# Half-partition indirect gathers for the unpicked embedding rows, their semaphore thresholds, and the order of first-layer dense matmuls in the last tile

A Trainium2 kernel in raw Bass, reviewed for correctness before it was run.

## The reference

~~~python
import numpy as np
import jax
import jax.numpy as jnp
def _softmax(x, axis=-1):
    return jax.nn.softmax(x, axis=axis)
def _gelu(x):
    return jax.nn.gelu(x, approximate=True)
def _silu(x):
    return jax.nn.silu(x)
def _sigmoid(x):
    return jax.nn.sigmoid(x)
def _layernorm(x, axis=-1, eps=1e-05):
    m = jnp.mean(x, axis=axis, keepdims=True)
    v = jnp.var(x, axis=axis, keepdims=True)
    return (x - m) / jnp.sqrt(v + eps)
def _scatter_add(tgt, idx, src, axis=0):
    return tgt.at[idx].add(src)
def _segment_sum(src, seg, n):
    return jax.ops.segment_sum(src, seg, n)
kernel_name = 'mk_dlrm_tower_d1_rec_r8_e0dba3'
def setup_inputs(seed: int=0):
    np.random.seed(seed)
    _w = jnp.asarray
    def _rec_inputs():
        import jax
        import jax.numpy as jnp
        _tk = jax.random.key(seed)
        ids = jnp.stack([jax.random.randint(jax.random.fold_in(_tk, 200 + f), (512,), 0, v, jnp.int32) for f, v in enumerate([125000, 1000, 1250, 1250, 12500, 1000, 1250, 12500, 1000, 12500, 1250, 12500, 12500, 12500, 12500, 12500, 12500, 1000, 1000, 1000, 1000, 1000, 1000, 1000, 1000, 1000])], axis=1)
        tbl_0 = 0.05 * jax.random.normal(jax.random.fold_in(_tk, 500 + 0), (125000, 128), jnp.float32)
        tbl_1 = 0.05 * jax.random.normal(jax.random.fold_in(_tk, 500 + 1), (1000, 128), jnp.float32)
        tbl_2 = 0.05 * jax.random.normal(jax.random.fold_in(_tk, 500 + 2), (1250, 128), jnp.float32)
        tbl_3 = 0.05 * jax.random.normal(jax.random.fold_in(_tk, 500 + 3), (1250, 128), jnp.float32)
        tbl_4 = 0.05 * jax.random.normal(jax.random.fold_in(_tk, 500 + 4), (12500, 128), jnp.float32)
        tbl_5 = 0.05 * jax.random.normal(jax.random.fold_in(_tk, 500 + 5), (1000, 128), jnp.float32)
        tbl_6 = 0.05 * jax.random.normal(jax.random.fold_in(_tk, 500 + 6), (1250, 128), jnp.float32)
        tbl_7 = 0.05 * jax.random.normal(jax.random.fold_in(_tk, 500 + 7), (12500, 128), jnp.float32)
        tbl_8 = 0.05 * jax.random.normal(jax.random.fold_in(_tk, 500 + 8), (1000, 128), jnp.float32)
        tbl_9 = 0.05 * jax.random.normal(jax.random.fold_in(_tk, 500 + 9), (12500, 128), jnp.float32)
        tbl_10 = 0.05 * jax.random.normal(jax.random.fold_in(_tk, 500 + 10), (1250, 128), jnp.float32)
        tbl_11 = 0.05 * jax.random.normal(jax.random.fold_in(_tk, 500 + 11), (12500, 128), jnp.float32)
        tbl_12 = 0.05 * jax.random.normal(jax.random.fold_in(_tk, 500 + 12), (12500, 128), jnp.float32)
        tbl_13 = 0.05 * jax.random.normal(jax.random.fold_in(_tk, 500 + 13), (12500, 128), jnp.float32)
        tbl_14 = 0.05 * jax.random.normal(jax.random.fold_in(_tk, 500 + 14), (12500, 128), jnp.float32)
        tbl_15 = 0.05 * jax.random.normal(jax.random.fold_in(_tk, 500 + 15), (12500, 128), jnp.float32)
        tbl_16 = 0.05 * jax.random.normal(jax.random.fold_in(_tk, 500 + 16), (12500, 128), jnp.float32)
        tbl_17 = 0.05 * jax.random.normal(jax.random.fold_in(_tk, 500 + 17), (1000, 128), jnp.float32)
        tbl_18 = 0.05 * jax.random.normal(jax.random.fold_in(_tk, 500 + 18), (1000, 128), jnp.float32)
        tbl_19 = 0.05 * jax.random.normal(jax.random.fold_in(_tk, 500 + 19), (1000, 128), jnp.float32)
        tbl_20 = 0.05 * jax.random.normal(jax.random.fold_in(_tk, 500 + 20), (1000, 128), jnp.float32)
        tbl_21 = 0.05 * jax.random.normal(jax.random.fold_in(_tk, 500 + 21), (1000, 128), jnp.float32)
        tbl_22 = 0.05 * jax.random.normal(jax.random.fold_in(_tk, 500 + 22), (1000, 128), jnp.float32)
        tbl_23 = 0.05 * jax.random.normal(jax.random.fold_in(_tk, 500 + 23), (1000, 128), jnp.float32)
        tbl_24 = 0.05 * jax.random.normal(jax.random.fold_in(_tk, 500 + 24), (1000, 128), jnp.float32)
        tbl_25 = 0.05 * jax.random.normal(jax.random.fold_in(_tk, 500 + 25), (1000, 128), jnp.float32)
        _rk = jax.random.fold_in(_tk, 7)
        r_dense_features = -0.000520686 + 1.00062 * jax.random.normal(jax.random.fold_in(_rk, 101), (512, 128), jnp.float32)
        W_top1 = 0.0405887 * jax.random.normal(jax.random.fold_in(_tk, 801), (607, 512), jnp.float32)
        W_top2 = 0.0441942 * jax.random.normal(jax.random.fold_in(_tk, 802), (512, 256), jnp.float32)
        W_top3 = 0.0625 * jax.random.normal(jax.random.fold_in(_tk, 803), (256, 1), jnp.float32)
        b_top1 = jnp.zeros((512,), jnp.float32)
        b_top2 = jnp.zeros((256,), jnp.float32)
        return (r_dense_features, ids, tbl_0, tbl_1, tbl_2, tbl_3, tbl_4, tbl_5, tbl_6, tbl_7, tbl_8, tbl_9, tbl_10, tbl_11, tbl_12, tbl_13, tbl_14, tbl_15, tbl_16, tbl_17, tbl_18, tbl_19, tbl_20, tbl_21, tbl_22, tbl_23, tbl_24, tbl_25, W_top1, b_top1, W_top2, b_top2, W_top3)
    r_dense_features, ids, tbl_0, tbl_1, tbl_2, tbl_3, tbl_4, tbl_5, tbl_6, tbl_7, tbl_8, tbl_9, tbl_10, tbl_11, tbl_12, tbl_13, tbl_14, tbl_15, tbl_16, tbl_17, tbl_18, tbl_19, tbl_20, tbl_21, tbl_22, tbl_23, tbl_24, tbl_25, W_top1, b_top1, W_top2, b_top2, W_top3 = _rec_inputs()
    def _L0_rec_setup():
        import jax, jax.numpy as jnp
        import numpy as np
        B, F, D = (2048, 26, 128)
        key = jax.random.key(seed)
        k1, k2 = jax.random.split(key)
        dense_features = jax.random.normal(k1, (B, D), dtype=jnp.float32)
        sparse_values = jax.random.normal(k2, (B, F, D), dtype=jnp.float32)
        return {'dense_features': dense_features, 'sparse_values': sparse_values}
    _L0_rec_all = _L0_rec_setup()
    _L0_rec_in = {k: v for k, v in _L0_rec_all.items() if k in ()}
    del _L0_rec_all
    return {'r_dense_features': r_dense_features, 'ids': ids, 'tbl_0': tbl_0, 'tbl_1': tbl_1, 'tbl_2': tbl_2, 'tbl_3': tbl_3, 'tbl_4': tbl_4, 'tbl_5': tbl_5, 'tbl_6': tbl_6, 'tbl_7': tbl_7, 'tbl_8': tbl_8, 'tbl_9': tbl_9, 'tbl_10': tbl_10, 'tbl_11': tbl_11, 'tbl_12': tbl_12, 'tbl_13': tbl_13, 'tbl_14': tbl_14, 'tbl_15': tbl_15, 'tbl_16': tbl_16, 'tbl_17': tbl_17, 'tbl_18': tbl_18, 'tbl_19': tbl_19, 'tbl_20': tbl_20, 'tbl_21': tbl_21, 'tbl_22': tbl_22, 'tbl_23': tbl_23, 'tbl_24': tbl_24, 'tbl_25': tbl_25, 'W_top1': W_top1, 'b_top1': b_top1, 'W_top2': W_top2, 'b_top2': b_top2, 'W_top3': W_top3}
def reference(r_dense_features, ids, tbl_0, tbl_1, tbl_2, tbl_3, tbl_4, tbl_5, tbl_6, tbl_7, tbl_8, tbl_9, tbl_10, tbl_11, tbl_12, tbl_13, tbl_14, tbl_15, tbl_16, tbl_17, tbl_18, tbl_19, tbl_20, tbl_21, tbl_22, tbl_23, tbl_24, tbl_25, W_top1, b_top1, W_top2, b_top2, W_top3):
    import jax
    import jax.numpy as jnp
    def _L0_rec_ref(dense_features, sparse_values):
        import jax, jax.numpy as jnp
        import numpy as np
        B, F, D = (2048, 26, 128)
        sd = jnp.einsum('bfd,bd->bf', sparse_values, dense_features)
        ss = jnp.einsum('bfd,bgd->bfg', sparse_values, sparse_values)
        iu, ju = jnp.triu_indices(F, k=1)
        pairs = ss[:, iu, ju]
        return jnp.concatenate([dense_features, sd, pairs], axis=1)
    e = jnp.stack([tbl_0[ids[:, 0]], tbl_1[ids[:, 1]], tbl_2[ids[:, 2]], tbl_3[ids[:, 3]], tbl_4[ids[:, 4]], tbl_5[ids[:, 5]], tbl_6[ids[:, 6]], tbl_7[ids[:, 7]], tbl_8[ids[:, 8]], tbl_9[ids[:, 9]], tbl_10[ids[:, 10]], tbl_11[ids[:, 11]], tbl_12[ids[:, 12]], tbl_13[ids[:, 13]], tbl_14[ids[:, 14]], tbl_15[ids[:, 15]], tbl_16[ids[:, 16]], tbl_17[ids[:, 17]], tbl_18[ids[:, 18]], tbl_19[ids[:, 19]], tbl_20[ids[:, 20]], tbl_21[ids[:, 21]], tbl_22[ids[:, 22]], tbl_23[ids[:, 23]], tbl_24[ids[:, 24]], tbl_25[ids[:, 25]]], axis=1)
    z = _L0_rec_ref(r_dense_features, e)
    z = z.reshape(z.shape[0], -1)
    h = jnp.concatenate([z, r_dense_features], axis=1)
    h = jnp.maximum(h @ W_top1 + b_top1, 0.0)
    h = jnp.maximum(h @ W_top2 + b_top2, 0.0)
    y = h @ W_top3
    return y
_drawn_inputs = setup_inputs
def setup_inputs(seed=0):
    import zlib
    import numpy as np
    out = dict(_drawn_inputs(seed))
    spreads = {'b_top1': (0.0, 0.1), 'b_top2': (0.0, 0.1)}
    factors = {}
    for name, (base, spread) in spreads.items():
        noise = np.random.default_rng([zlib.crc32(name.encode()), seed]).standard_normal(out[name].shape)
        drawn = base * np.exp(spread * noise) if base else spread * noise
        out[name] = jnp.asarray(drawn.astype(out[name].dtype))
    for name, factor in factors.items():
        out[name] = (out[name] * factor).astype(out[name].dtype)
    return out
~~~

## The kernel before

This version passed the check below.

~~~python
from contextlib import ExitStack
import numpy as np
import concourse.bass as bass
from concourse import mybir
F32 = mybir.dt.float32
BF16 = mybir.dt.bfloat16
F16 = mybir.dt.float16
I32 = mybir.dt.int32
U32 = mybir.dt.uint32
ALU = mybir.AluOpType
ACT = mybir.ActivationFunctionType
P = 128
PER_BANK = 4
QUADRANT = 32
GROUPS = P // QUADRANT
def build_dlrm_tower(nc, dense, ids, tables, w_top1, b_top1, w_top2, b_top2, w_top3, out):
    B, D = dense.shape
    F = ids.shape[1]
    H1, H2 = w_top2.shape
    TILES = B // P
    PICKED = 7
    SLOTS = F + 1
    ROWS = SLOTS - PICKED
    LOTS = -(-ROWS // PER_BANK)
    QUADS = P // GROUPS
    PER_GRAM_BANK = QUADS // 2
    COLUMNS = SLOTS - 1
    PAIRS = SLOTS * (SLOTS - 1) // 2
    CHUNKS = -(-PAIRS // P)
    M1, M2 = H1 // P, H2 // P
    LAST = TILES - 1
    PAIRS0 = D
    DENSE1 = PAIRS0 + PAIRS
    VECTORS = M1 + 2 * M2
    picked = tables[F - PICKED:]
    CELLS = 8
    TABLE_P = picked[0].shape[0] // CELLS
    TABLE_BUFS = 3
    assert D == P and B == TILES * P and CHUNKS == 3 and M1 == 4 and M2 == 2 and B == 512
    assert w_top1.shape[0] == DENSE1 + D
    assert all(t.shape[0] == TABLE_P * CELLS <= 2048 for t in picked) and TABLE_P <= P
    def lot(k):
        return range(PER_BANK * k, min(PER_BANK * (k + 1), ROWS))
    pair_place = [sum(COLUMNS - k for k in range(c)) for c in range(COLUMNS)]
    chunk_rows = [min(P, PAIRS - P * c) for c in range(CHUNKS)]
    BATCHES = -(-COLUMNS // GROUPS)
    batch_columns = [range(GROUPS * k, min(GROUPS * (k + 1), COLUMNS)) for k in range(BATCHES)]
    chunk_batches = [1 + max(k for k in range(BATCHES) if pair_place[batch_columns[k][0]] < P * (c + 1))
                     for c in range(CHUNKS)]
    early = [list(range(LOTS * x // (PICKED - 1), LOTS * (x + 1) // (PICKED - 1))) for x in range(PICKED - 1)] + [[]]
    dense_v = dense.rearrange("(p t) d -> p t d", t=TILES)
    ids_v = ids.rearrange("(p t) f -> p t f", t=TILES)
    out_v = out.rearrange("(p t) o -> p (t o)", t=TILES)
    with ExitStack() as ctx:
        def sb(name, shape, dt=F32):
            return ctx.enter_context(nc.sbuf_tensor(name, shape, dt))
        def ps(name, shape):
            return ctx.enter_context(nc.psum_tensor(name, shape, F32))
        def sem(name):
            return ctx.enter_context(nc.semaphore(name))
        ident = sb("ident", [P, P])
        index = sb("index", [P, TILES, F], I32)
        rows = sb("rows", [P, TILES, ROWS, D])
        feat = sb("feat", [P, TILES, P, SLOTS + 1])
        dense_t = sb("dense_t", [P, TILES, P])
        picked_ids = sb("picked_ids", [P, TILES, PICKED])
        id_rows = sb("id_rows", [PICKED, B], F16)
        spread = sb("spread", [PICKED, PICKED, TABLE_P], F16)
        row_number = sb("row_number", [TABLE_P, CELLS])
        id_wide = sb("id_wide", [TABLE_P, 2, B], F16)
        one_hot = sb("one_hot", [TABLE_P, 2, CELLS, B], BF16)
        table = sb("table", [TABLE_P, TABLE_BUFS, CELLS * D])
        beyond = sb("beyond", [TABLE_P, CELLS * D])
        high = sb("high", [TABLE_P, 2, CELLS * D], BF16)
        mid = sb("mid", [TABLE_P, 2, CELLS * D], BF16)
        low = sb("low", [TABLE_P, 2, CELLS * D], BF16)
        gram = sb("gram", [P, COLUMNS, QUADS])
        pairs = sb("pairs", [QUADS, GROUPS, PAIRS])
        pairs_t = sb("pairs_t", [P, CHUNKS, P])
        h1 = sb("h1", [P, M1, P])
        h2 = sb("h2", [P, M2, P])
        w1_pairs = sb("w1_pairs", [P, CHUNKS, H1])
        w1_dense2 = sb("w1_dense2", [P, 2, H1])
        w1_dense = sb("w1_dense", [P, H1])
        w2 = sb("w2", [P, M1, H2])
        vectors = sb("vectors", [VECTORS, P])
        columns = sb("columns", [P, VECTORS])
        scores = sb("scores", [P, TILES])
        turned = [ps(f"turned{i}", [P, PER_BANK, P]) for i in range(2)]
        product = [ps(f"product{i}", [P, PER_GRAM_BANK, QUADRANT]) for i in range(2)]
        quad = [ps(f"quad{i}", [P, PER_BANK, GROUPS, QUADRANT]) for i in range(2)]
        late = ps("late", [P, 512])
        first = ps("first", [P, 512])
        id_wide_ps = [late, first]
        looked_up = [quad[i][:].rearrange("p a j s -> p (a j s)") for i in range(2)]
        pairs_ps = [product[0][:, 0:4, :].rearrange("p a b -> p (a b)"),
                    product[1][:, 0:4, :].rearrange("p a b -> p (a b)"), late[:, 0:P]]
        h1_ps = [[first[:, P * m:P * (m + 1)] for m in range(M1)]] * LAST + [
            [first[:, 0:P], first[:, P:2 * P], turned[1][:, 0, :], turned[1][:, 1, :]]]
        h1_starts = [(0,)] * LAST + [(0, 2)]
        h2_ps = [[late[:, P * m:P * (m + 1)] for m in range(M2)]] * LAST + [
            [late[:, 0:P], product[1][:, 0:4, :].rearrange("p a b -> p (a b)")]]
        h2_starts = [(0,)] * LAST + [(0, 1)]
        score_ps = late[:, 0:1]
        index_loaded = sem("index_loaded")
        dense_loaded = sem("dense_loaded")
        table_loaded = [sem(f"table_loaded{x}") for x in range(PICKED)]
        lot_gathered = [[sem(f"lot_gathered{t}_{k}") for k in range(LOTS)] for t in range(TILES)]
        w1_pairs_loaded = sem("w1_pairs_loaded")
        w1_dense_loaded = sem("w1_dense_loaded")
        w2_loaded = sem("w2_loaded")
        vectors_loaded = sem("vectors_loaded")
        ident_zeroed = sem("ident_zeroed")
        ident_ready = sem("ident_ready")
        row_number_ready = sem("row_number_ready")
        picked_ids_ready = sem("picked_ids_ready")
        id_rows_made = sem("id_rows_made")
        id_rows_kept = sem("id_rows_kept")
        spread_ready = sem("spread_ready")
        id_wide_made = sem("id_wide_made")
        id_wide_kept = sem("id_wide_kept")
        one_hot_made = sem("one_hot_made")
        high_made = sem("high_made")
        beyond_made = sem("beyond_made")
        mid_made = sem("mid_made")
        low_made = sem("low_made")
        looked_up_made = sem("looked_up_made")
        looked_up_kept = sem("looked_up_kept")
        w1_summed = sem("w1_summed")
        product_zeroed = sem("product_zeroed")
        columns_turned = sem("columns_turned")
        columns_ready = sem("columns_ready")
        lot_turned = sem("lot_turned")
        lot_even_kept = sem("lot_even_kept")
        lot_odd_kept = sem("lot_odd_kept")
        product_made = sem("product_made")
        product0_kept = sem("product0_kept")
        product1_kept = sem("product1_kept")
        quads_turned = sem("quads_turned")
        quads_even_kept = sem("quads_even_kept")
        quads_odd_kept = sem("quads_odd_kept")
        pairs_turned = sem("pairs_turned")
        pairs_even_kept = sem("pairs_even_kept")
        pairs_odd_kept = sem("pairs_odd_kept")
        h1_made = sem("h1_made")
        h1_kept = sem("h1_kept")
        h1_top_kept = sem("h1_top_kept")
        h2_made = sem("h2_made")
        h2_kept = sem("h2_kept")
        h2_top_kept = sem("h2_top_kept")
        score_made = sem("score_made")
        score_kept = sem("score_kept")
        stored = sem("stored")
        block = ctx.enter_context(nc.Block())
        EVEN, ODD = (LOTS + 1) // 2, LOTS // 2
        EVEN_B, ODD_B = (BATCHES + 1) // 2, BATCHES // 2
        EVEN_C, ODD_C = (CHUNKS + 1) // 2, CHUNKS // 2
        def keep_lot(copy, tile, k):
            s = lot(k)
            return copy(feat[:, tile, :, s[0]:s[-1] + 1].rearrange("d b s -> d s b"),
                        turned[k % 2][:, 0:len(s), :])
        def keep_product(copy, k):
            q = slice(PER_GRAM_BANK * k, PER_GRAM_BANK * (k + 1))
            return copy(gram[:, :, q].rearrange("p c q -> p q c"), product[k][:, :, 0:COLUMNS])
        def keep_batch(copy, k):
            for i, c in enumerate(batch_columns[k]):
                last = copy(pairs[:, :, pair_place[c]:pair_place[c] + COLUMNS - c],
                            quad[k % 2][QUADS * i:QUADS * (i + 1), k // 2, :, c + 1:SLOTS])
            return last
        def load_table(eng, x):
            eng.dma_start(table[:, x % TABLE_BUFS, :],
                          picked[x].rearrange("(p c) d -> p (c d)", c=CELLS)).then_inc(table_loaded[x], 16)
        @block.sync
        def _(sp):
            sp.dma_start(index[:], ids_v).then_inc(index_loaded, 16)
            load_table(sp, 1)
            load_table(sp, 2)
            sp.dma_start(rows[:, :, 0, :], dense_v).then_inc(dense_loaded, 16)
            at = 0
            for v, m in [(b_top1, M1), (b_top2, M2), (w_top3, M2)]:
                flat = v.rearrange("n o -> (n o)") if len(v.shape) == 2 else v
                sp.dma_start(vectors[at:at + m, :],
                             flat.rearrange("(m p) -> m p", m=m)).then_inc(vectors_loaded, 16)
                at += m
            for x in range(TABLE_BUFS, PICKED):
                sp.wait_ge(beyond_made, x - TABLE_BUFS + 1)
                load_table(sp, x)
            for c, row in enumerate([0, DENSE1]):
                sp.dma_start(w1_dense2[:, c, :], w_top1[row:row + D, :]).then_inc(w1_dense_loaded, 16)
            sp.dma_start(w2[:], w_top2.rearrange("(c p) n -> p c n", p=P)).then_inc(w2_loaded, 16)
            for c, n in enumerate(chunk_rows):
                row = PAIRS0 + P * c
                sp.dma_start(w1_pairs[0:n, c, :], w_top1[row:row + n, :]).then_inc(w1_pairs_loaded, 16)
            sp.wait_ge(score_kept, TILES)
            sp.dma_start(out_v, scores[:]).then_inc(stored, 16)
            sp.wait_ge(stored, 16)
        @block.gpsimd
        def _(pool):
            pool.wait_ge(ident_zeroed, 1)
            nc.gpsimd.affine_select(out=ident[:], in_=ident[:], compare_op=ALU.not_equal, fill=1.0, base=0,
                                    pattern=[[-1, P]], channel_multiplier=1).then_inc(ident_ready, 1)
            nc.gpsimd.iota(row_number[:], pattern=[[1, CELLS]], base=0, channel_multiplier=CELLS,
                           allow_small_or_imprecise_dtypes=True).then_inc(row_number_ready, 1)
            pool.wait_ge(index_loaded, 16)
            for tile in range(TILES):
                for s in range(1, ROWS):
                    nc.gpsimd.indirect_dma_start(
                        out=rows[:, tile, s, :], out_offset=None, in_=tables[s - 1],
                        in_offset=bass.IndirectOffsetOnAxis(ap=index[:, tile, s - 1:s].bitcast(U32), axis=0),
                    ).then_inc(lot_gathered[tile][s // PER_BANK], 16)
        @block.tensor
        def _(pe):
            pe.wait_ge(ident_ready, 1)
            pe.wait_ge(picked_ids_ready, 1)
            for tile in range(TILES):
                mm = pe.transpose(late[0:PICKED, P * tile:P * (tile + 1)], picked_ids[:, tile, :], ident[:])
            mm.then_inc(id_rows_made, 1)
            def widen(x):
                if x >= 2:
                    pe.wait_ge(id_wide_kept, x - 1)
                pe.matmul(id_wide_ps[x % 2][0:TABLE_P, :], spread[:, x, :], id_rows[:],
                          start=True, stop=True).then_inc(id_wide_made, 1)
            def look_up(x):
                if x >= 2:
                    pe.wait_ge(looked_up_kept, x - 1)
                for n, (part, made) in enumerate([(high, high_made), (mid, mid_made), (low, low_made)]):
                    pe.wait_ge(made, x + 1)
                    for c in range(CELLS):
                        if n == 0:
                            pe.wait_ge(one_hot_made, CELLS * x + c + 1)
                        mm = pe.matmul(looked_up[x % 2], part[:, x % 2, D * c:D * (c + 1)],
                                       one_hot[:, x % 2, c, :], start=(n == 0 and c == 0),
                                       stop=(n == 2 and c == CELLS - 1))
                mm.then_inc(looked_up_made, 1)
            def turn_lot(tile, k):
                if tile == 0 and k == 0:
                    pe.wait_ge(dense_loaded, 16)
                pe.wait_ge(lot_gathered[tile][k], 16 * len([s for s in lot(k) if s > 0]))
                if k % 2:
                    pe.wait_ge(lot_odd_kept, ODD * tile + k // 2)
                else:
                    pe.wait_ge(lot_even_kept, EVEN * tile + k // 2)
                for s in lot(k):
                    mm = pe.transpose(turned[k % 2][:, s % PER_BANK, :], rows[:, tile, s, :], ident[:])
                mm.then_inc(lot_turned, 1)
            def multiply(tile, bank):
                if bank == 0:
                    pe.wait_ge(lot_even_kept, EVEN * (tile + 1))
                    pe.wait_ge(lot_odd_kept, ODD * (tile + 1))
                if tile == 0:
                    pe.wait_ge(looked_up_kept, PICKED)
                    pe.wait_ge(product_zeroed, 1)
                for q in range(PER_GRAM_BANK):
                    for j in range(GROUPS):
                        f = feat[:, tile, QUADS * j + PER_GRAM_BANK * bank + q, 0:SLOTS]
                        mm = pe.matmul(product[bank][QUADRANT * j:QUADRANT * j + SLOTS, q, 0:SLOTS], f, f,
                                       start=True, stop=True)
                mm.then_inc(product_made, 1)
            def turn_batches(tile, parity):
                if parity:
                    pe.wait_ge(quads_odd_kept, ODD_B * tile)
                else:
                    pe.wait_ge(product0_kept, tile + 1)
                    pe.wait_ge(product1_kept, tile + 1)
                    pe.wait_ge(quads_even_kept, EVEN_B * tile)
                for k in range(parity, BATCHES, 2):
                    cols = batch_columns[k]
                    mm = pe.transpose(quad[parity][0:QUADS * len(cols), k // 2, :, :]
                                      .rearrange("p j s -> p (j s)"),
                                      gram[:, cols[0]:cols[-1] + 1, :].rearrange("p c q -> p (c q)"), ident[:])
                mm.then_inc(quads_turned, 1)
            def turn_pairs(tile, c):
                n, rows_ = chunk_batches[c], chunk_rows[c]
                pe.wait_ge(quads_even_kept, EVEN_B * tile + (n + 1) // 2)
                pe.wait_ge(quads_odd_kept, ODD_B * tile + n // 2)
                if c == 2:
                    if tile:
                        pe.wait_ge(score_kept, tile)
                    else:
                        pe.wait_ge(columns_ready, 1)
                for j in range(GROUPS):
                    mm = pe.transpose(pairs_ps[c][0:rows_, QUADS * j:QUADS * (j + 1)],
                                      pairs[:, j, P * c:P * c + rows_], ident[0:QUADS, 0:QUADS])
                mm.then_inc(pairs_turned, 1)
            def layer1_dense(tile, blocks=range(M1)):
                if tile:
                    pe.wait_ge(h1_kept, M1 * tile)
                else:
                    pe.wait_ge(w1_summed, 1)
                for m in blocks:
                    pe.matmul(h1_ps[tile][m], w1_dense[:, P * m:P * (m + 1)], dense_t[:, tile, :],
                              start=(m in h1_starts[tile]), stop=False, skip_group_check=True)
            def layer1_pairs(tile, c):
                if tile == 0 and c == 0:
                    pe.wait_ge(w1_pairs_loaded, 16 * CHUNKS)
                if c % 2:
                    pe.wait_ge(pairs_odd_kept, ODD_C * tile + c // 2 + 1)
                else:
                    pe.wait_ge(pairs_even_kept, EVEN_C * tile + c // 2 + 1)
                rows_ = chunk_rows[c]
                for m in range(M1):
                    mm = pe.matmul(h1_ps[tile][m], w1_pairs[0:rows_, c, P * m:P * (m + 1)], pairs_t[0:rows_, c, :],
                                   start=False, stop=(c == CHUNKS - 1), skip_group_check=True)
                    if c == CHUNKS - 1 and (m == M1 - 1 or m + 1 in h1_starts[tile]):
                        mm.then_inc(h1_made, 1)
            def layer2(tile):
                if tile == 0:
                    pe.wait_ge(w2_loaded, 16)
                for c in range(M1):
                    if tile == LAST and c >= 2:
                        pe.wait_ge(h1_top_kept, c - 1)
                    else:
                        pe.wait_ge(h1_kept, M1 * tile + c + 1)
                    for m in range(M2):
                        mm = pe.matmul(h2_ps[tile][m], w2[:, c, P * m:P * (m + 1)], h1[:, c, :],
                                       start=(c == 0 and m in h2_starts[tile]), stop=(c == M1 - 1),
                                       skip_group_check=True)
                mm.then_inc(h2_made, 1)
            def layer3(tile):
                pe.wait_ge(h2_kept, tile + 1)
                if tile == LAST:
                    pe.wait_ge(h2_top_kept, 1)
                for c in range(M2):
                    mm = pe.matmul(score_ps, h2[:, c, :], columns[:, M1 + M2 + c:M1 + M2 + c + 1],
                                   start=(c == 0), stop=(c == M2 - 1))
                mm.then_inc(score_made, 1)
            pe.wait_ge(spread_ready, 1)
            pe.wait_ge(id_rows_kept, 1)
            widen(0)
            for x in range(PICKED):
                if x + 1 < PICKED:
                    widen(x + 1)
                look_up(x)
                for k in early[x]:
                    turn_lot(0, k)
            pe.wait_ge(id_wide_kept, PICKED)
            pe.wait_ge(vectors_loaded, 48)
            pe.transpose(late[:, 0:VECTORS], vectors[:], ident[0:VECTORS, 0:VECTORS]).then_inc(columns_turned, 1)
            for tile in range(LAST):
                multiply(tile, 0)
                if tile:
                    layer3(tile - 1)
                multiply(tile, 1)
                turn_lot(tile + 1, 0)
                turn_lot(tile + 1, 1)
                turn_batches(tile, 0)
                turn_batches(tile, 1)
                layer1_dense(tile)
                turn_pairs(tile, 0)
                turn_lot(tile + 1, 2)
                turn_pairs(tile, 1)
                layer1_pairs(tile, 0)
                turn_pairs(tile, 2)
                layer1_pairs(tile, 1)
                layer1_pairs(tile, 2)
                for k in range(3, LOTS):
                    turn_lot(tile + 1, k)
                layer2(tile)
            multiply(LAST, 0)
            layer3(LAST - 1)
            layer1_dense(LAST, range(0, 2))
            multiply(LAST, 1)
            turn_batches(LAST, 0)
            turn_batches(LAST, 1)
            layer1_dense(LAST, range(2, M1))
            turn_pairs(LAST, 0)
            turn_pairs(LAST, 1)
            layer1_pairs(LAST, 0)
            turn_pairs(LAST, 2)
            layer1_pairs(LAST, 1)
            layer1_pairs(LAST, 2)
            layer2(LAST)
            layer3(LAST)
        @block.vector
        def _(dve):
            nc.vector.memset(ident[:], 0.0).then_inc(ident_zeroed, 1)
            dve.wait_ge(index_loaded, 16)
            nc.vector.tensor_copy(picked_ids[:], index[:, :, F - PICKED:F]).then_inc(picked_ids_ready, 1)
            dve.wait_ge(ident_ready, 1)
            nc.vector.tensor_copy(spread[:], ident[0:PICKED, 0:PICKED].unsqueeze(2)
                                  .to_broadcast([PICKED, PICKED, TABLE_P])).then_inc(spread_ready, 1)
            dve.wait_ge(id_rows_made, 1)
            nc.vector.tensor_copy(id_rows[:], late[0:PICKED, :]).then_inc(id_rows_kept, 1)
            dve.wait_ge(row_number_ready, 1)
            def keep_even_lot(tile, k):
                dve.wait_ge(lot_turned, LOTS * tile + k + 1)
                if k == 0:
                    nc.vector.tensor_copy(dense_t[:, tile, :], turned[0][:, 0, :])
                keep_lot(nc.vector.tensor_copy, tile, k).then_inc(lot_even_kept, 1)
            for x in range(PICKED):
                dve.wait_ge(high_made, x + 1)
                if x:
                    dve.wait_ge(low_made, x)
                nc.vector.tensor_tensor(beyond[:], table[:, x % TABLE_BUFS, :], high[:, x % 2, :],
                                        ALU.subtract).then_inc(beyond_made, 1)
                dve.wait_ge(id_wide_kept, x + 1)
                if x >= 2:
                    dve.wait_ge(looked_up_made, x - 1)
                for c in range(CELLS):
                    nc.vector.tensor_scalar(one_hot[:, x % 2, c, :], id_wide[:, x % 2, :], row_number[:, c:c + 1],
                                            None, ALU.is_equal).then_inc(one_hot_made, 1)
                dve.wait_ge(mid_made, x + 1)
                nc.vector.tensor_tensor(low[:, x % 2, :], beyond[:], mid[:, x % 2, :],
                                        ALU.subtract).then_inc(low_made, 1)
                if x:
                    for k in early[x - 1]:
                        if k % 2 == 0:
                            keep_even_lot(0, k)
            nc.vector.memset(product[0][:], 0.0)
            nc.vector.memset(product[1][:], 0.0).then_inc(product_zeroed, 1)
            for k in early[PICKED - 1]:
                if k % 2 == 0:
                    keep_even_lot(0, k)
            dve.wait_ge(w1_dense_loaded, 32)
            nc.vector.tensor_tensor(w1_dense[:], w1_dense2[:, 0, :], w1_dense2[:, 1, :],
                                    ALU.add).then_inc(w1_summed, 1)
            dve.wait_ge(columns_turned, 1)
            nc.vector.tensor_copy(columns[:], late[:, 0:VECTORS]).then_inc(columns_ready, 1)
            def keep_even_batch(tile, k):
                dve.wait_ge(quads_turned, 2 * tile + 1)
                if tile and k == 0:
                    dve.wait_ge(pairs_turned, CHUNKS * tile)
                keep_batch(nc.vector.tensor_copy, k).then_inc(quads_even_kept, 1)
            def keep_even_pairs(tile, c):
                dve.wait_ge(pairs_turned, CHUNKS * tile + c + 1)
                if tile and c == 0:
                    dve.wait_ge(h1_made, tile)
                nc.vector.tensor_copy(pairs_t[0:chunk_rows[c], c, :],
                                      pairs_ps[c][0:chunk_rows[c], :]).then_inc(pairs_even_kept, 1)
            def keep_score(tile):
                dve.wait_ge(score_made, tile + 1)
                nc.vector.tensor_copy(scores[:, tile:tile + 1], score_ps).then_inc(score_kept, 1)
            for tile in range(TILES):
                dve.wait_ge(product_made, 2 * tile + 1)
                if tile:
                    dve.wait_ge(quads_turned, 2 * tile)
                keep_product(nc.vector.tensor_copy, 0).then_inc(product0_kept, 1)
                if tile:
                    keep_score(tile - 1)
                if tile < LAST:
                    keep_even_lot(tile + 1, 0)
                keep_even_batch(tile, 0)
                keep_even_batch(tile, 2)
                keep_even_pairs(tile, 0)
                keep_even_batch(tile, 4)
                keep_even_batch(tile, 6)
                if tile < LAST:
                    keep_even_lot(tile + 1, 2)
                keep_even_pairs(tile, 2)
                if tile < LAST:
                    for k in range(4, LOTS, 2):
                        keep_even_lot(tile + 1, k)
            dve.wait_ge(h1_made, LAST + 2)
            dve.wait_ge(h2_made, LAST)
            for m in range(2, M1):
                nc.vector.tensor_scalar(h1[:, m, :], h1_ps[LAST][m], columns[:, m:m + 1], 0.0,
                                        ALU.add, ALU.max).then_inc(h1_top_kept, 1)
            dve.wait_ge(h2_made, LAST + 1)
            dve.wait_ge(score_made, LAST)
            nc.vector.tensor_scalar(h2[:, 1, :], h2_ps[LAST][1], columns[:, M1 + 1:M1 + 2], 0.0,
                                    ALU.add, ALU.max).then_inc(h2_top_kept, 1)
            keep_score(LAST)
        @block.scalar
        def _(act):
            load_table(act, 0)
            def keep_looked_up(x):
                act.wait_ge(looked_up_made, x + 1)
                nc.scalar.copy(feat[:, :, :, ROWS + x].rearrange("d t b -> d (t b)"),
                               looked_up[x % 2]).then_inc(looked_up_kept, 1)
            def keep_odd_lot(tile, k):
                act.wait_ge(lot_turned, LOTS * tile + k + 1)
                keep_lot(nc.scalar.copy, tile, k).then_inc(lot_odd_kept, 1)
            for x in range(PICKED):
                act.wait_ge(table_loaded[x], 16)
                if x >= 2:
                    act.wait_ge(looked_up_made, x - 1)
                nc.scalar.copy(high[:, x % 2, :], table[:, x % TABLE_BUFS, :]).then_inc(high_made, 1)
                act.wait_ge(id_wide_made, x + 1)
                if x >= 2:
                    act.wait_ge(one_hot_made, CELLS * (x - 1))
                nc.scalar.copy(id_wide[:, x % 2, :], id_wide_ps[x % 2][0:TABLE_P, :]).then_inc(id_wide_kept, 1)
                act.wait_ge(beyond_made, x + 1)
                nc.scalar.copy(mid[:, x % 2, :], beyond[:]).then_inc(mid_made, 1)
                if x:
                    keep_looked_up(x - 1)
                    for k in early[x - 1]:
                        if k % 2:
                            keep_odd_lot(0, k)
            keep_looked_up(PICKED - 1)
            for k in early[PICKED - 1]:
                if k % 2:
                    keep_odd_lot(0, k)
            for tile in range(TILES):
                act.wait_ge(product_made, 2 * tile + 2)
                if tile:
                    act.wait_ge(quads_turned, 2 * tile)
                keep_product(nc.scalar.copy, 1).then_inc(product1_kept, 1)
                if tile < LAST:
                    keep_odd_lot(tile + 1, 1)
                act.wait_ge(quads_turned, 2 * tile + 2)
                if tile:
                    act.wait_ge(pairs_turned, CHUNKS * tile)
                for k in range(1, BATCHES, 2):
                    keep_batch(nc.scalar.copy, k).then_inc(quads_odd_kept, 1)
                act.wait_ge(pairs_turned, CHUNKS * tile + 2)
                if tile:
                    act.wait_ge(h1_made, tile)
                nc.scalar.copy(pairs_t[:, 1, :], pairs_ps[1]).then_inc(pairs_odd_kept, 1)
                act.wait_ge(h1_made, tile + 1)
                if tile == 0:
                    act.wait_ge(columns_ready, 1)
                else:
                    act.wait_ge(h2_made, tile)
                for m in range(M1 if tile < LAST else 2):
                    nc.scalar.activation(h1[:, m, :], h1_ps[tile][m], ACT.Relu,
                                         bias=columns[:, m:m + 1]).then_inc(h1_kept, 1)
                if tile < LAST:
                    for k in range(3, LOTS, 2):
                        keep_odd_lot(tile + 1, k)
                act.wait_ge(h2_made, tile + 1)
                if tile:
                    act.wait_ge(score_made, tile)
                for m in range(M2 if tile < LAST else 1):
                    last = nc.scalar.activation(h2[:, m, :], h2_ps[tile][m], ACT.Relu,
                                                bias=columns[:, M1 + m:M1 + m + 1])
                last.then_inc(h2_kept, 1)
def kernel(**inputs):
    import concourse.bacc as bacc
    from concourse.bass_utils import run_bass_kernel_spmd
    nc = bacc.Bacc("TRN2", target_bir_lowering=False, num_devices=1)
    arrays, aps = {}, {}
    for name, value in inputs.items():
        a = np.ascontiguousarray(value)
        arrays[f"in_{name}"] = a
        aps[name] = nc.dram_tensor(f"in_{name}", a.shape, mybir.dt.from_np(a.dtype), kind="ExternalInput").ap()
    batch, fields = inputs["ids"].shape
    out = nc.dram_tensor("scores_out", (batch, 1), F32, kind="ExternalOutput").ap()
    build_dlrm_tower(nc, aps["r_dense_features"], aps["ids"], [aps[f"tbl_{f}"] for f in range(fields)],
                     aps["W_top1"], aps["b_top1"], aps["W_top2"], aps["b_top2"], aps["W_top3"], out)
    r = run_bass_kernel_spmd(nc, [arrays], core_ids=[0])
    return r.results[0]["scores_out"]
~~~

## The change

Each 128-row indirect gather into `rows` becomes two 64-row gathers, one for each half of the partitions, so that the row fetches are issued as smaller transfers. The waits in `turn_lot` rise from 16 to 32 per slot to count both halves. In the last tile the dense part of layer 1 for output blocks 2 and 3 is issued ahead of `turn_batches`, which gives TensorE useful work while the Gram products are still being evacuated.

~~~diff
--- before.py
+++ after.py
@@ -203,12 +203,13 @@
                            allow_small_or_imprecise_dtypes=True).then_inc(row_number_ready, 1)
             pool.wait_ge(index_loaded, 16)
             for tile in range(TILES):
                 for s in range(1, ROWS):
-                    nc.gpsimd.indirect_dma_start(
-                        out=rows[:, tile, s, :], out_offset=None, in_=tables[s - 1],
-                        in_offset=bass.IndirectOffsetOnAxis(ap=index[:, tile, s - 1:s].bitcast(U32), axis=0),
-                    ).then_inc(lot_gathered[tile][s // PER_BANK], 16)
+                    for h in range(2):
+                        nc.gpsimd.indirect_dma_start(
+                            out=rows[64*h:64*h+64, tile, s, :], out_offset=None, in_=tables[s - 1],
+                            in_offset=bass.IndirectOffsetOnAxis(ap=index[0:64, tile, s - 1:s].bitcast(U32), axis=0),
+                        ).then_inc(lot_gathered[tile][s // PER_BANK], 16)
         @block.tensor
         def _(pe):
             pe.wait_ge(ident_ready, 1)
             pe.wait_ge(picked_ids_ready, 1)
@@ -234,9 +235,9 @@
                 mm.then_inc(looked_up_made, 1)
             def turn_lot(tile, k):
                 if tile == 0 and k == 0:
                     pe.wait_ge(dense_loaded, 16)
-                pe.wait_ge(lot_gathered[tile][k], 16 * len([s for s in lot(k) if s > 0]))
+                pe.wait_ge(lot_gathered[tile][k], 32 * len([s for s in lot(k) if s > 0]))
                 if k % 2:
                     pe.wait_ge(lot_odd_kept, ODD * tile + k // 2)
                 else:
                     pe.wait_ge(lot_even_kept, EVEN * tile + k // 2)
@@ -359,11 +360,11 @@
             multiply(LAST, 0)
             layer3(LAST - 1)
             layer1_dense(LAST, range(0, 2))
             multiply(LAST, 1)
+            layer1_dense(LAST, range(2, M1))
             turn_batches(LAST, 0)
             turn_batches(LAST, 1)
-            layer1_dense(LAST, range(2, M1))
             turn_pairs(LAST, 0)
             turn_pairs(LAST, 1)
             layer1_pairs(LAST, 0)
             turn_pairs(LAST, 2)
~~~

## The check

The check is the build for the chip, then a run in the instruction-level simulator with its race detector on. The run must end, and the outputs must be finite and agree with the reference within bounds. The ways it can end:

A. it passes
B. a data race: two accesses to the same memory (SBUF, PSUM or DRAM) that nothing orders, a PSUM bank conflict among them
C. a semaphore race: a wait that different increments can meet, or an increment or clear that is not ordered with a wait and can change what the wait sees
D. deadlock or hang: instructions wait on each other for ever, whether the build finds the cycle, the simulator stops, or the run times out
E. NaN or inf turns up in an output or on the way
F. wrong values: finite, but they differ from the reference by more than the check allows
G. a read of memory that was never written or still holds another tile's data, or an access out of bounds
H. the build refuses the kernel: no space, an operand or instruction that the hardware rules do not allow, or a check of the builder such as low-precision accumulation
I. the chip stops the program with an error

## The review, before the run

**Gather indices (least trusted).** `index` is loaded from `ids.rearrange("(p t) f -> p t f", t=TILES)`, so partition p holds batch items 4p to 4p+3. The old call gathered 128 rows with `index[:, tile, s - 1:s]`, and row p landed in `rows[p, tile, s, :]`.

The new destination follows the loop, `rows[64*h:64*h+64, tile, s, :]`. The offset operand does not: `ap=index[0:64, tile, s - 1:s]` contains no `h`. With h=0, partitions 0–63 receive their own ids' rows. With h=1, partitions 64–127 receive the rows chosen by partitions 0–63. Partition 64+i needs the ids of items 4(64+i)+t and gets those of items 4i+t.

No later line repairs this. `turn_lot` transposes `rows[:, tile, s, :]` with all 128 partitions as the batch axis. Slot 0 comes from `dense_v` and the seven picked slots come from `picked_ids`, both over all partitions. So batch columns 64–127 of every tile pair correct dense and picked features with 19 embeddings of other items. That is 256 of the 512 outputs.

**Size of the error.** One dense·embedding feature has standard deviation about 0.05·√128 = 0.57. Replacing 19 of them by independent draws moves a layer 1 preactivation by about 0.0406·√19·0.8 = 0.14. The preactivation's own spread is about 0.67, mostly from the two dense blocks. That is roughly 20% on half the batch, before the pair features are counted. An fp32 comparison should not absorb it.

**Bounds and NaN.** Both halves use ids drawn for the same table `tables[s - 1]`, so every index is in range. The two destinations cover all 128 partitions, so nothing in `rows` is left unwritten. Values stay finite.

**Gather semaphores.** ROWS = 20 and LOTS = 5. Lot 0 has three gathered slots, now six DMAs of 16, which makes 96. Other lots have eight DMAs, which makes 128. The waits are `32 * len(...)`, so 96 and 128. Each is the full total, so no partial completion can satisfy it. Each tile and lot has its own semaphore.

**Gather races.** The two halves write disjoint partitions and only read `index`, after `index_loaded` reaches 16. `rows` has a separate region per tile and slot, so no region is reused.

**Moved `layer1_dense(LAST, range(2, M1))`.** It writes `turned[1][:, 0:2, :]`. The last writer was `turn_lot(LAST, 3)` and the last reader was ScalarE's `keep_odd_lot`. `multiply(LAST, 0)` already waits for `lot_odd_kept` at ODD·4 = 8, so both are finished before the moved matmuls.

Its own wait, `h1_kept` at M1·LAST = 12, was already met by the call for blocks 0 and 1, so no cycle is added. `dense_t[:, LAST, :]` is written by VectorE before lot 0's `lot_even_kept`, which the same `multiply` waits for.

**Accumulation state.** Block 2 carries `start`, since `h1_starts[LAST]` is `(0, 2)`. Block 3 follows it in the same bank with its bits cleared, and so overwrites. As the Trainium skill page "PSUM — Partial Sum Buffer" explains, a `first_mm` clears bits over its own bank only. The transposes now issued in between go to `quad`, `product` and `late`, and none of them touches `turned[1]`. `layer1_pairs` then accumulates as before.

**`h1_made`.** The last tile still increments twice, at m=1 and m=3 of the final chunk. ScalarE waits for LAST+1 and VectorE for LAST+2, both unchanged.

**Build.** The out and offset operands both have 64 partitions, and dtypes are unchanged. A builder rule that ties the offset's partitions to the destination's is conceivable, but nothing in the code points to one.

**Rest.** The table lookup, Gram, pairs, layer 2 and layer 3 code is untouched from the version that passed.

Chances: A 3%, B 2%, C 1%, D 1%, E 0.5%, F 89%, G 1%, H 2%, I 0.5%.

Forecast: F.

## The result

The version gave wrong values.

~~~text
output 0 (512, 1): relative error 2.236e-01 (under 2e-2 is asked for); farthest at (311, 0): 0.330624520778656 for 0.12270589172840118
~~~

## Why

**The fault.** The change splits each 128-row gather into two 64-row gathers. The destination follows the loop variable: `out=rows[64*h:64*h+64, tile, s, :]`. The offset operand does not: `ap=index[0:64, tile, s - 1:s].bitcast(U32)`. Both trips of `for h in range(2)` therefore use the ids held in partitions 0 to 63.

`ids.rearrange("(p t) f -> p t f", t=TILES)` with TILES = 4 puts batch item 4p + t in partition p of tile t. For h = 0, partition p gets the rows of its own item. For h = 1, partition 64 + i should get the rows of item 4(64 + i) + t and gets those of item 4i + t.

ROWS is 27 − 7 = 20, so slots 1 to 19 are affected, which is 19 of the 26 embeddings. Slot 0 comes from `dense_v` and the seven picked slots from `picked_ids`; both cover all 128 partitions and stay right. `turn_lot` transposes all 128 partitions of `rows[:, tile, s, :]`, so batch columns 64 to 127 of every tile mix the features of two items. That touches 256 of the 512 outputs.

**The message.** Item 311 is 4·77 + 3, so it sits in partition 77 of tile 3. Partition 77 is 64 + 13, in the upper half. Its 19 gathered embeddings were those of item 4·13 + 3 = 55. The value there is off by about 0.21, and the overall relative error is 2.236e-01 against a limit of 2e-2. Everything stays finite and initialised, because the ids are in range for the same table and both halves of `rows` are written.

**Repair.** None is shown. The idea, not run, is to make the offsets follow the destination:

~~~python
in_offset=bass.IndirectOffsetOnAxis(ap=index[64*h:64*h+64, tile, s - 1:s].bitcast(U32), axis=0),
~~~

If the builder accepts an offset operand that starts at partition 64, each partition would again be addressed by its own id. Going back to the single 128-partition gather, with the wait at 16 per slot, restores lines that passed in the earlier version.

**Lines with no part in it, by reading.** The wait of `32 * len(...)` matches the doubled increments: 3·2·16 = 96 for lot 0 and 4·2·16 = 128 for the other lots. Going back to 16 while keeping the split would be a new fault.

The moved `layer1_dense(LAST, range(2, M1))` writes `turned[1]`. `multiply(LAST, 0)`, earlier on the same engine, already waits for `lot_odd_kept` at 2·4 = 8, so the last read of that buffer's earlier contents is over. The calls it moved past are the two `turn_batches`, which write only `quad`. Its accumulation order is unchanged.

**What the evidence does not settle.** The two edits were run together, and the one printed element lies in tile 3, which is LAST, the tile where the matmuls were moved. The position thus fits the upper-half prediction but does not by itself clear the reorder; the code does that. The message gives neither the number of wrong elements nor the formula of the relative error, so 2.236e-01 is not derived exactly. Whether the builder and simulator accept an offset operand that starts at partition 64 is also not shown.

## On a chip

The same harm would be done on a chip: the instruction names the wrong partitions for its offsets, so the upper half of each tile would silently receive other items' embeddings. This rests on the code alone; no chip run is shown.

## The review in hindsight

The review was right in both cause and letter. The deciding step was to compare the partition range of the destination with that of the offset operand and to see that the latter "contains no `h`". It then followed `rows` into `turn_lot` and found nothing that repairs the upper half.

It also closed the neighbouring letters with code: in-range ids and full coverage of `rows` against NaN and unwritten reads, and 96 and 128 against the semaphore totals. Its estimate of about 20% in the layer 1 preactivations on half the batch made it likely that the error would be too large for the check, whose 2e-2 bound was not yet printed. It is an estimate at layer 1, not of the reported output metric, so its closeness to 2.236e-01 should not be read as a derivation.

One wording to read with care: it lists, correctly, `quad`, `product` and `late` as the targets of transposes "now issued in between". The reorder newly places only the two `turn_batches` there, which write `quad`; `turn_pairs` came between the dense and pair matmuls before as well. The conclusion is unaffected.

## What to carry to other kernels

When one instruction is split into a loop over partition ranges, check that every operand indexed by the split partitions carries the loop variable, the offset or index operand of an indirect DMA included. Matching shapes, in-range indices and correct semaphore totals do not show that the right rows were fetched. Map the worst element that is reported back through the layout to its partition and tile, and see whether it falls in the suspected range and whether another edit touches the same place.
